# A change to a kernel

A Trainium2 kernel in raw Bass. Each change is traced through the code before it is run; then its result is given, and at the end why.

## The inputs

The reference program's inputs, by name, type and shape:

~~~text
x: float32 [1, 256, 512]
ctx_512: float32 [1, 4096, 128]
L0_xattn_Wq: float32 [2048, 512]
L0_xattn_w_kc_q: float32 [16, 128, 384]
L0_xattn_w_kc_kv: float32 [16, 128, 128]
L0_xattn_W_qr: float32 [16, 384, 64]
L0_xattn_W_kr: float32 [16, 128, 64]
L0_xattn_Wo: float32 [512, 2048]
L0_attn_ln_w: float32 [512]
L0_attn_ln_b: float32 [512]
L0_attn_W_in: float32 [512, 1536]
L0_attn_W_out: float32 [512, 512]
L0_ffn_w1: float32 [1408, 512]
L0_ffn_w2: float32 [512, 1408]
L0_ffn_w3: float32 [1408, 512]
~~~

## The kernel

This version passes the check below. Parts that the changes do not touch are left out, as marked.

~~~python
import concourse.bass as bass
from concourse import mybir
from contextlib import ExitStack
TOK = 256
TT = TOK // 128
DM = 512
DK = DM // 128
KEYS = 4096
DC = 128
XH = 16
HK = 128
DCQ = 384
QC = DCQ // 128
RR = 64
AH = 16
DH = DM // AH
ROT = DH // 2
HPG = 128 // DH
FG = DM // 128
FF = 1408
FC = FF // 128
EPS = 1e-5
MAGIC = 12582912.0
def program(nc, x_in, ctxT, kcos, ksin, qcos, qsin, wq, wkcq, wqr, wkr, wkv, wo,
            ln_w, ln_b, w_q, w_k, w_v, w_out, acos, asin, w1, w2, w3, out):
    f32, f32r, bf16, f16 = mybir.dt.float32, mybir.dt.float32r, mybir.dt.bfloat16, mybir.dt.float16
    ALU, ACT, AX = mybir.AluOpType, mybir.ActivationFunctionType, mybir.AxisListType
    KB = 1024
    EXLAG, LOLAG, AVLAG, CXLAG = 8, 16, 24, 32
    TURN, LAST = 48, 6
    KSCALE, QSCALE, PSCALE = 2.0 ** 15, 2.0 ** 15, 2.0 ** 15
    TINY = 1e-30
    NCH = KEYS // 512
    SPLIT_STEPS = (12, 14, 16, 17, 18, 19, 20, 21)
    PRODUCT_STEPS = (18, 19, 20, 21, 22, 23)
    EARLY = NCH
    KEY_STEP = (0, 3, 5, 7, 8, 10, 11, 12)
    HIGH_FIRST = (0, 3, 6, NCH)
    LOW_FIRST = (0, 2, 4, NCH)
    STEPS = XH + 6
    QKV_BANK = ((4, 2, 3), (5, 6, 3))
    HPARTS = ((0, 6 * 128), (6 * 128, FF))
    ASCALE = float(DH) ** -0.5
    WPIECES = 8
    UNITS = AH // 2
    ctx = ExitStack()
    with ctx:
        A = 16512
        B = A + 64 * KB
        C = B + 32 * KB
        D = C + 32 * KB
        EF = D + 32 * KB
        G = EF + 28 * KB
        def at(name, offset, shape, dt=f32):
            return nc.alloc_sbuf_tensor_at(name, shape, dt, offset=offset)
        WQG = 4
# ... lines 57 to 69 left out
        VH = at("VH", A + 48 * KB, [128, KEYS // 128, 128], f16)
        VL = at("VL", A + 56 * KB, [128, KEYS // 128, 128], f16)
        KH = at("KH", B + 16 * KB, [128, KEYS], f16)
        KL = at("KL", B + 24 * KB, [128, KEYS], f16)
        split = at("split", C, [128, 4, 16, 2, 128], f16)
        QF = at("QF", D, [128, XH, TOK])
# ... lines 76 to 82 left out
        wo_lo = [at(f"wo_lo{k}", o, [128, XH // 2, DM], f32r) for k, o in enumerate((B, D + 16 * KB))]
        wo_hi = at("wo_hi", A, [128, XH, DM], f32r)
        winq_sb = at("winq_sb", C, [128, DK, DM])
        wink_sb = at("wink_sb", C + 8 * KB, [128, DK, DM])
        winv_sb = at("winv_sb", EF, [128, DK, DM])
        wout_sb = at("wout_sb", D, [128, FG, DM])
        h1 = at("h1", A + 54 * KB, [128, TT, DM])
        z1 = at("z1", A + 58 * KB, [128, TT, DM])
        kT = at("kT", D + 16 * KB, [128, FG, TOK])
        v_sb = at("v_sb", C + 16 * KB, [128, TT, DM])
        qT = at("qT", EF + 16 * KB, [128, TT, FG, 128])
        qkn = at("qkn", EF + 20 * KB, [128, TT, 2, DM])
        prob = at("prob", C, [128, 4, 2, TT, TOK])
        pT = at("pT", B + 23 * KB, [128, 4, TT, TOK])
        arz = at("arz", EF + 24 * KB, [128, 2, TOK])
        w1_sb = at("w1_sb", A + 32 * KB, [128, DK * FF])
        w3_sb = at("w3_sb", A, [128, DK * FF])
        w2_sb = at("w2_sb", B, [128, FC * DM])
        w1b = at("w1b", EF, [128, DK * FF], bf16)
        w3b = at("w3b", A + 32 * KB, [128, DK * FF], bf16)
        w2b = at("w2b", A + 43 * KB, [128, FC * DM], bf16)
        h2 = at("h2", C, [128, TT, DM])
        h2b = at("h2b", C + 4 * KB, [128, TT, DM], bf16)
        h2T = at("h2T", C + 6 * KB, [128, TT, DM], bf16)
# ... lines 107 to 111 left out
        def small(name, shape, dt=f32):
            size = 4 if dt == f32 or dt == f32r else 2
            for n in shape[1:]:
                size *= n
            t = at(name, off[0], shape, dt)
            off[0] += (size + 31) // 32 * 32
            return t
# ... lines 119 to 124 left out
        ident = small("ident", [128, 128])
        ones = small("ones", [128, 128])
# ... lines 127 to 129 left out
        cT = small("cT", [128, FG, TOK])
# ... lines 131 to 167 left out
        warm = small("warm", [128, 3])
        acs = small("acs", [128, TT, 2, ROT])
        assert off[0] <= 229344, off[0]
        ps = ctx.enter_context(nc.psum_tensor("ps", [128, 8 * 512], f32))
        def bank(n, a=0, b=512):
            return ps[:, n * 512 + a:n * 512 + b]
        def sem(name):
            return ctx.enter_context(nc.semaphore(name))
        aav_done = sem("aav_done")
        aexp_done = sem("aexp_done")
        anm_done = sem("anm_done")
        ao_done = sem("ao_done")
        apT_done = sem("apT_done")
        ascore_done = sem("ascore_done")
        av_done = sem("av_done")
        acc_copied = sem("acc_copied")
        cT_done = sem("cT_done")
        const_done = sem("const_done")
        const_step = sem("const_step")
# ... lines 187 to 249 left out
        v_copied = sem("v_copied")
# ... lines 251 to 260 left out
        wmean_done = sem("wmean_done")
# ... lines 262 to 266 left out
        wsum_done = sem("wsum_done")
# ... lines 268 to 284 left out
        def wait(eng, sem, value):
            if not isinstance(value, int) or value > 0:
                eng.wait_ge(sem, value)
        def attention_loop(eng, step, start, end):
            for s in range(TURN - 16 + start, TURN):
                step(0, s)
            for s in range(TURN):
                step(1, s)
            with eng.Fori(2, LAST) as i:
                for s in range(TURN):
                    step(i, s)
            for s in range(end):
                step(LAST, s)
        def global_step(i, s):
            return TURN * (i - 1) + 16 + s
        def active(i, s, lag):
            return not isinstance(i, int) or lag <= global_step(i, s) < 16 * XH + lag
        def row_of(i, s, lag):
            r = (s - lag) // 8
            return 6 * i + r - 4, r % 6
        def wq_pair(w, q):
            first = 2 * q % WQG * HK
            return w[:, 2 * q // WQG % 2, :, first:first + 2 * HK]
        def score_bank(s):
            r, c = s // 8, s % 8 // 2
            return (r + 2 + c) % 3 * 2
        def last_turn(i):
            return isinstance(i, int) and i == LAST
        def absorbed(a):
            return bank(6, TOK, 2 * TOK) if a == 0 else bank(7, 0, TOK)
        def split_slot(r, half):
            return r % 2 * 2 + half
        def wo_part(w, h):
            return w[h // (XH // 2)][:, h % (XH // 2), :]
        block = ctx.enter_context(nc.Block())
        @block.sync
        def _(sp):
            def load_wq(g):
                if g >= 2:
                    sp.wait_ge(qhk_done, 2 * (g - 1))
                sp.dma_start(wq_sb[:, g % 2], wq[g]).then_inc(wq_in[g], 16)
            def load_wkcq(g):
                if g >= 2:
                    sp.wait_ge(qbig_done, 4 * (g - 1))
                sp.dma_start(wkcq_sb[:, g % 2], wkcq[:, g * WQG:(g + 1) * WQG, :]).then_inc(wkcq_in[g], 16)
            def load_ctx(n):
                if n >= 4:
                    sp.wait_ge(kr_done, n - 3)
                blk = slice(n * 512, (n + 1) * 512)
                s = stage[:, n % 4]
                sp.dma_start(keys[:, blk], ctxT[:, blk]).then_inc(ctx_in[n % 4], 16)
                sp.dma_start(s[0:64, 0], ctxT[64:128, blk]).then_inc(ctx_in[n % 4], 16)
                sp.dma_start(s[64:128, 0], ctxT[0:64, blk]).then_inc(ctx_in[n % 4], 16)
                sp.dma_start(s[:, 1], kcos[:, blk]).then_inc(ctx_in[n % 4], 16)
                sp.dma_start(s[:, 2], ksin[:, blk]).then_inc(ctx_in[n % 4], 16)
            def load_wqr(k):
                part = slice(k * XH // 4 * QC, (k + 1) * XH // 4 * QC)
                sp.dma_start(wqr_sb[:, 0, part], wqr[:, 0, part]).then_inc(wqr_in[k], 16)
                sp.dma_start(wqr_sb[:, 1, part], wqr[:, 1, part]).then_inc(wqr_in[k], 16)
# ... lines 344 to 377 left out
            for k in range(4):
                heads = slice(k * XH // 4, (k + 1) * XH // 4)
                sp.dma_start(wkv_sb[:, heads, :], wkv[:, heads, :]).then_inc(wkv_in, 16)
            sp.wait_ge(qpart_done, XH)
            sp.dma_start(lnp[:, 0], ln_w).then_inc(lnp_in, 16)
# ... lines 383 to 385 left out
            def turn_row(r):
                for c in range(4):
                    sp.wait_ge(lo_done, 2 * r + c // 2 + 1)
                    if r > 0:
                        sp.wait_ge(av_done, 8 * (r - 1) + 2 * c + 2)
                    part = split[:, split_slot(r, c // 2), c % 2 * 8:c % 2 * 8 + 8]
                    sp.dma_start_transpose(pT16[:, c].rearrange("p b x q -> p (b x) q"),
                                           part.rearrange("p b x k -> p (b x k)")).then_inc(pt_in[c], 16)
# ... lines 394 to 411 left out
        def _(pool):
            nc.gpsimd.memset(ident[:, :], 0.0).then_inc(const_step, 1)
            nc.gpsimd.memset(identb[:, :], 0.0).then_inc(const_step, 1)
            pool.wait_ge(const_step, 2)
            for m in (ident, identb):
                nc.gpsimd.affine_select(out=m[:, :], in_=m[:, :], compare_op=ALU.not_equal, fill=1.0, base=0,
                                        pattern=[[-1, 128]], channel_multiplier=1).then_inc(const_done, 1)
            nc.gpsimd.memset(ones[:, :], 1.0).then_inc(const_done, 1)
            nc.gpsimd.memset(eps[:, :], EPS).then_inc(const_done, 1)
            def query_sum(h):
                if 0 <= h < XH:
                    pool.wait_ge(qrot_done, 5 * (h + 1))
                    nc.gpsimd.tensor_tensor(qrope[:, h % 4], qrope[:, h % 4], qrot[:, h % 2],
                                            ALU.add).then_inc(qrope_done, 1)
            for p in range(STEPS):
                query_sum(p - 2)
                if p in KEY_STEP:
# ... lines 429 to 431 left out
                    key = keys[:, n * 512:(n + 1) * 512]
                    nc.gpsimd.tensor_tensor(key, key, s[:, 1], ALU.mult).then_inc(kmul_done, 1)
                    nc.gpsimd.tensor_tensor(s[:, 0], s[:, 0], s[:, 2], ALU.mult).then_inc(kmul_done, 1)
            def head_queries(h):
                k = (h + 2) % 3
                pool.wait_ge(qfac_done, 1 if h < 2 else 2)
                wait(pool, scores_done, 8 * (h - 2))
                nc.gpsimd.tensor_scalar(qscaled[:, :], QF[:, h, :], qfac[:, h:h + 1], None, ALU.mult).then_inc(qscaled_done, 1)
                nc.gpsimd.tensor_copy(qback[:, k:k + 1], qunscale[:, h:h + 1]).then_inc(qcur_done, 1)
                pool.wait_ge(qscaled_done, h)
                nc.gpsimd.tensor_copy(qcur[:, k, 0], qscaled[:, :]).then_inc(qcur_done, 1)
                pool.wait_ge(qcur_done, 3 * h - 1)
                nc.gpsimd.tensor_tensor(qcur[:, k, 1], qscaled[:, :], qcur[:, k, 0], ALU.subtract).then_inc(qcur_done, 1)
                pool.wait_ge(qcur_done, 3 * h)
            def context_row(row):
                pool.wait_ge(acc_copied, row + 1)
                nc.gpsimd.tensor_tensor(ctx_rows[:, row, :], acc[:, row % 2, 0], acc[:, row % 2, 1], ALU.add)\
                    .then_inc(ctxc_done, 1)
            pool.wait_ge(qhk_done, XH // 2)
            for h in range(1, 3):
                head_queries(h)
            for row in range(2 * XH):
                if row % 2 == 1 and row // 2 + 3 < XH:
                    head_queries(row // 2 + 3)
                context_row(row)
            pool.wait_ge(xo_done, TT)
            for t in range(TT):
                pool.wait_ge(z_done, TT + 2 * t + 1)
                nc.gpsimd.tensor_tensor(x_sb[:, t, :], x_sb[:, t, :], h1[:, t, :], ALU.add).then_inc(x2_done, 1)
            def weight_magic(j, wf):
                pool.wait_ge(wscale_done, j + 1)
                for k in range(WPIECES):
                    part = slice(k * DK * FF // WPIECES, (k + 1) * DK * FF // WPIECES)
                    nc.gpsimd.tensor_scalar(wf[:, part], wf[:, part], wscale[:, j:j + 1], MAGIC, ALU.mult, ALU.add)\
                        .then_inc(wmagic_done, 1)
            def weight_round(j, wf, wb):
                for k in range(WPIECES):
                    part = slice(k * DK * FF // WPIECES, (k + 1) * DK * FF // WPIECES)
                    pool.wait_ge(wmagic_done, WPIECES * j + k + 1)
                    nc.gpsimd.tensor_scalar(wb[:, part], wf[:, part], -MAGIC, 1.0, ALU.add, ALU.mult)\
                        .then_inc(wround_done, 1)
# ... lines 473 to 486 left out
        def _(pe):
            def transposes(dst, src, n, idn=ident):
                for c in range(n):
                    last = nc.tensor.transpose(dst[:, c * 128:(c + 1) * 128], src[:, c * 128:(c + 1) * 128], idn[:, :])
                return last
            def token_transposes(src, first, count):
                for t in range(TT):
                    for c in range(DK):
                        o = ps[:, first * 512 + c * TOK + t * 128:first * 512 + c * TOK + t * 128 + 128]
                        last = nc.tensor.transpose(o, src[:, t, c * 128:(c + 1) * 128], ident[:, :])
                last.then_inc(count, 1)
            def keep_busy(n, b):
                for _ in range(n):
                    nc.tensor.matmul(bank(b), identb[:, :], identb[:, 0:1].broadcast_to([128, 512]),
                                     start=True, stop=True)
            pe.wait_ge(const_done, 4)
            keep_busy(14, 2)
            def value_product(n):
                if n == 0:
                    pe.wait_ge(wkv_in, 64)
                    pe.wait_ge(row_copied, 8 * XH)
                pe.wait_ge(ctxc_done, 4 * n + 4)
                wait(pe, ctxl_lo_done, n - 1)
                for a in range(2):
                    last = nc.tensor.matmul(bank(n % 2, a * TOK, (a + 1) * TOK), wkv_sb[:, 2 * n + a, :],
                                            ctx_c[:, 2 * n + a, :], start=True, stop=True)
                last.then_inc(ctxl_ps, 1)
            def output_product(t, h):
                if t == 0:
                    pe.wait_ge(wo_lo_done, h + 1)
                    pe.wait_ge(ctxl_lo_done, h // 2 + 1)
                tok = slice(t * 128, (t + 1) * 128)
                nc.tensor.matmul(bank(2 + t), ctxl_hi[:, h, tok], wo_hi[:, h, :], start=(h == 0), stop=False)
                nc.tensor.matmul(bank(2 + t), ctxl_hi[:, h, tok], wo_part(wo_lo, h), start=False, stop=False)
                last = nc.tensor.matmul(bank(2 + t), ctxl_lo[:, h, tok], wo_hi[:, h, :], start=False, stop=(h == XH - 1))
                if h == XH - 1:
                    last.then_inc(xo_done, 1)
# ... lines 524 to 575 left out
            def query_total(k):
                heads = ((0, 2), (2, XH))[k]
                pe.wait_ge(qtotal_done, k + 1)
                if k == 1:
                    pe.wait_ge(qpart_done, XH)
                nc.tensor.matmul(bank((1, 7)[k], 0, heads[1] - heads[0]), ones[:, :], qtotal[:, heads[0]:heads[1]],
                                 start=True, stop=True).then_inc(qtotal_ps, 1)
            pe.wait_ge(z_done, TT)
            token_transposes(z0, 0, zT_done)
            for p in range(STEPS):
# ... lines 586 to 622 left out
                if n >= 0 and n % 2 == 0 and n < XH:
                    if n == 0:
                        pe.wait_ge(wkr_in, 32)
                    pe.wait_ge(qr_copied, n // 2 + 1)
                    wait(pe, qpart_done, n)
                    for a in range(2):
                        part = slice(a * RR, (a + 1) * RR)
# ... lines 630 to 640 left out
            for first in (0, XH // 2):
                for t in range(TT):
                    for h in range(len(PRODUCT_STEPS) if t == 0 and first == 0 else first, first + XH // 2):
                        output_product(t, h)
                        if first == 0 and t == 1 and h == 1:
                            value_product(XH // 2 - 1)
            def tile_transposes(src, b, count, idn=ident):
                transposes(bank(b), src, DK).then_inc(count, 1)
            def weight_sum(j, dst):
                pe.wait_ge(wtot_done, j + 1)
                nc.tensor.matmul(dst, ones[:, :], wtot[:, j:j + 1], start=True, stop=True).then_inc(wsum_done, 1)
            def project(t, j, chunks=range(DK)):
                w = (wink_sb, winq_sb, winv_sb)[j]
                pe.wait_ge(win_in, 48)
                for c in chunks:
                    if j == 0:
                        pe.wait_ge(hTn_done, t * DK + c + 1)
                    last = nc.tensor.matmul(bank(QKV_BANK[t][j]), hTn[:, c, t * 128:(t + 1) * 128], w[:, c, :],
                                            start=(c == 0), stop=(c == DK - 1))
                if c == DK - 1:
                    last.then_inc(qkv_done, 1)
# ... lines 662 to 672 left out
            for t in range(TT):
# ... lines 674 to 678 left out
                if t == 0:
                    pe.wait_ge(v_copied, 1)
                    project(1, 2, range(DK // 2))
            project(1, 2, range(DK // 2, DK))
            def head_scores(v):
                g, first = v // 2, v % 2 * 2
                if v == 0:
                    pe.wait_ge(qkn_done, 2 * TT)
                    pe.wait_ge(kT_done, TT)
                    pe.wait_ge(qT_done, TT)
                if v == 1:
                    pe.wait_ge(wmean_done, 1)
                wait(pe, aexp_done, 4 * (v - 1))
                for t in range(TT):
                    for x in range(2):
                        part = slice((first + x) * DH, (first + x + 1) * DH)
                        last = nc.tensor.matmul(bank(4 + v % 2 * 2 + x, t * TOK, (t + 1) * TOK), qT[part, t, g, :],
                                                kT[part, g, :], start=True, stop=True, tile_position=((first + x) * DH, 0))
                last.then_inc(ascore_done, 1)
            def head_transposes(v):
                for x in range(2):
                    pe.wait_ge(aexp_done, 4 * v + 2 * x + 2)
                    wait(pe, pT_done[x], v)
                    for k in range(TT):
                        for t in range(TT):
                            o = (k * TT + t) * 128
                            last = nc.tensor.transpose(bank(x, o, o + 128), prob[:, v % 4, x, t, k * 128:(k + 1) * 128],
                                                       ident[:, :])
                    last.then_inc(apT_done, 1)
            def head_products(v):
                g, first = v // 2, v % 2 * 2
                wait(pe, cT_done, v - 1)
                if v == 0:
                    pe.wait_ge(v_copied, 2)
                if v in (0, 4):
                    pe.wait_ge(wmean_done, v // 4 + 2)
                for x in range(2):
                    pe.wait_ge(pT_done[x], v + 1)
                o = (2 + v % 2) * 512 + g % 2 * TOK
                for k in range(TT):
                    for x in range(2):
                        a = first + x
                        nc.tensor.matmul(ps[a * DH:(a + 1) * DH, o:o + TOK],
                                         v_sb[:, k, (4 * g + a) * DH:(4 * g + a + 1) * DH], pT[:, a, k, :],
                                         start=(k == 0), stop=(k == TT - 1), tile_position=(0, a * DH))
                    for x in range(2):
                        a = 2 - first + x
                        last = nc.tensor.matmul(ps[a * DH:(a + 1) * DH, o:o + TOK], ones[:, 0:DH], pT[:, first + x, k, :],
                                                start=(k == 0), stop=(k == TT - 1), tile_position=(0, a * DH))
                last.then_inc(aav_done, 1)
            head_scores(0)
            head_scores(1)
            for v in range(UNITS):
                head_transposes(v)
                if v + 2 < UNITS:
                    head_scores(v + 2)
                if v == 0:
                    weight_sum(1, bank(2, 0, 1))
                if v == 4:
                    pe.wait_ge(cT_done, 3)
                    weight_sum(2, bank(2, 0, 1))
                if v >= 1:
                    head_products(v - 1)
            head_products(UNITS - 1)
            pe.wait_ge(wout_in, 16)
            for t in range(TT):
                pe.wait_ge(x2_done, t + 1)
                nc.tensor.matmul(bank(6 + t), ident[:, :], x_sb[:, t, :], start=True, stop=False)
                for g in range(FG):
                    if t == 0:
                        pe.wait_ge(cT_done, 2 * g + 2)
                    last = nc.tensor.matmul(bank(6 + t), cT[:, g, t * 128:(t + 1) * 128], wout_sb[:, g, :],
                                            start=False, stop=(g == FG - 1))
                last.then_inc(ao_done, 1)
            def quantised_transposes(t):
                pe.wait_ge(h2b_done, t + 1)
                for c in range(DK):
                    last = nc.tensor.transpose(bank(6 + t).bitcast(bf16)[:, c * 128:(c + 1) * 128],
                                               h2b[:, t, c * 128:(c + 1) * 128], identb[:, :])
                last.then_inc(h2T_ps, 1)
            def hidden_transposes(t):
                for k, (a, b) in enumerate(HPARTS):
                    pe.wait_ge(hb_done, 2 * t + k + 1)
                    wait(pe, hT_done, 2 * (t - 1) + k + 1)
                    for c in range(a // 128, b // 128):
                        o = bank(6 + k).bitcast(bf16)[:, c * 128 - a:(c + 1) * 128 - a]
                        last = nc.tensor.transpose(o, hb[:, t, c * 128:(c + 1) * 128], identb[:, :])
                    last.then_inc(hT_ps, 1)
# ... lines 767 to 802 left out
        def _(act):
            def root(count, tiles=slice(0, TT)):
                act.wait_ge(var_done, count)
                nc.scalar.activation(sd[:, tiles], mv[:, tiles, 1], ACT.Sqrt, bias=eps[:, 0:1]).then_inc(sd_done, 1)
# ... lines 807 to 811 left out
            def key_high(n):
                act.wait_ge(kscale_done, 1)
                key = slice(n * 512, (n + 1) * 512)
                nc.scalar.activation(KH[:, key], keys[:, key], ACT.Identity, scale=kscale[:, 0:1]).then_inc(kh_done, 1)
            for p in range(STEPS):
# ... lines 817 to 821 left out
                if n >= 0 and n % 2 == 0 and n < XH:
                    act.wait_ge(qabs_done, n // 2 + 1)
                    for a in range(2):
                        nc.scalar.activation(QF[:, n + a, :], absorbed(a), ACT.Copy).then_inc(qf_done, 1)
                        wait(act, qpart_done, n + a)
                        nc.scalar.activation(qabsolute[:, :], absorbed(a), ACT.Abs, accum_out=qpart[:, n + a:n + a + 1])\
                            .then_inc(qpart_done, 1)
                n = p - 5
                if n >= 0 and n % 2 == 0 and n < XH:
                    act.wait_ge(qr_done, n + 2)
                    wait(act, qabs_done, n // 2 - 1)
                    nc.scalar.activation(qrT[:, n // 2 % 2, :], bank(6, 0, TOK), ACT.Copy).then_inc(qr_copied, 1)
                if p - 2 in KEY_STEP:
# ... lines 835 to 847 left out
            def context_high(n):
                act.wait_ge(ctxl_ps, n + 1)
                nc.scalar.activation(ctxl_hi[:, 2 * n:2 * n + 2, :].rearrange("p h t -> p (h t)"), bank(n % 2), ACT.Copy)\
                    .then_inc(ctxl_hi_done, 1)
            def output_weight_high(h):
                if h % 4 == 0:
                    act.wait_ge(wo_in[h // 4], 64)
                if h in (0, XH // 2):
                    act.wait_ge(lo_done, 4 * XH - 4 if h == 0 else 4 * XH - 2)
                nc.scalar.activation(wo_hi[:, h, :], wo_part(wo_sb, h), ACT.Copy).then_inc(wo_hi_done, 1)
            def accumulator_copy(row, par):
                act.wait_ge(av_done, 8 * row + 8)
                wait(act, ctxc_done, row - 1)
                nc.scalar.activation(acc[:, par].rearrange("p x q -> p (x q)"), bank(6 + par, 0, 256), ACT.Identity,
                                     scale=unscale[:, 0:1]).then_inc(acc_copied, 1)
            def attention_step(i, s):
# ... lines 864 to 874 left out
                if s % 8 in (3, 4) and active(i, s, EXLAG):
# ... lines 876 to 881 left out
                    for c in range(2 * half, 2 * half + 2):
                        wait(act, pt_in[c], 16 * (row - 1))
                    nc.scalar.activation(split[:, split_slot(r, half), :, 0, :], rows[:, k, half * 2048:(half + 1) * 2048].rearrange(
                        "p (b k) -> p b k", k=128), ACT.Identity, scale=rz[:, k:k + 1]).then_inc(hi_done, 1)
# ... lines 886 to 895 left out
            def scale_shift(t):
                act.wait_ge(zT_done, 2 + t)
                act.wait_ge(lnp_in, 64)
                for c in range(DK):
                    nc.scalar.activation(hTn[:, c, t * 128:(t + 1) * 128], bank(t, c * 128, (c + 1) * 128), ACT.Identity,
                                         bias=lnp[:, 1, c:c + 1], scale=lnp[:, 0, c:c + 1]).then_inc(hTn_done, 1)
            def abs_sum(j, c):
                wf, loaded = ((w1_sb, w1_in), (w3_sb, w3_in), (w2_sb, w2_in))[j]
                if c == 0:
                    act.wait_ge(loaded, 16)
                wait(act, junk_done, 4 * j + c)
                n = wf.shape[1] // 4
                nc.scalar.activation(junk[:, 0:n], wf[:, c * n:(c + 1) * n], ACT.Abs,
                                     accum_out=wpart[:, j, c:c + 1]).then_inc(junk_done, 1)
            def natural_copy(t, j):
                act.wait_ge(qkv_done, 3 * t + j + 1)
                nc.scalar.activation(qkn[:, t, j, :], bank(QKV_BANK[t][j]), ACT.Copy).then_inc(qkn_done, 1)
            def transposed_copies(t):
                act.wait_ge(qkT_done, 2 * t + 2)
                nc.scalar.activation(qT[:, t, :, :].rearrange("p g t -> p (g t)"), bank(2), ACT.Copy, scale=ASCALE)\
                    .then_inc(qT_done, 1)
# ... lines 917 to 933 left out
            transposed_copies(1)
            nc.scalar.activation(warm[:, 1:2], ones[:, 0:1], ACT.Exp).then_inc(warm_done, 1)
            abs_sum(1, 3)
            def exponentials(v):
                act.wait_ge(anm_done, v + 1)
                wait(act, apT_done, 2 * (v - 3))
                for x in range(2):
                    for t in range(TT):
                        k = 2 * x + t
                        nc.scalar.activation(prob[:, v % 4, x, t, :], bank(4 + v % 2 * 2 + x, t * TOK, (t + 1) * TOK),
                                             ACT.Exp, bias=anm[:, v, k:k + 1]).then_inc(aexp_done, 1)
            def probabilities_out(v):
                act.wait_ge(apT_done, 2 * v + 2)
                wait(act, aav_done, v - 1)
                nc.scalar.activation(pT[:, v % 2 * 2 + 1].rearrange("p k t -> p (k t)"), bank(1), ACT.Copy)\
                    .then_inc(pT_done[1], 1)
            exponentials(0)
            for v in range(UNITS):
                if v + 1 < UNITS:
                    exponentials(v + 1)
                probabilities_out(v)
                if v < 4:
                    abs_sum(2, v)
            def residual_copy(t):
                nc.scalar.activation(x_sb[:, t, :], bank(6 + t), ACT.Copy).then_inc(x3_done, 1)
            root(7, slice(0, 1))
            residual_copy(0)
            act.wait_ge(h2T_ps, 1)
            nc.scalar.activation(h2T[:, 0, :], bank(6).bitcast(bf16)[:, 0:DM], ACT.Copy).then_inc(h2T_done, 1)
            root(8, slice(1, 2))
            residual_copy(1)
            nc.scalar.activation(warm[:, 2:3], ones[:, 0:1], ACT.Silu).then_inc(warm_done, 1)
            for t in range(TT):
                act.wait_ge(up1_done, t + 1)
                act.wait_ge(cw_done, t + 1)
                nc.scalar.activation(gate[:, t, :], ps[:, 0:FF], ACT.Silu, scale=cw[:, 0, t:t + 1]).then_inc(gate_done, 1)
                if t == 0:
                    act.wait_ge(h2T_ps, 2)
                    nc.scalar.activation(h2T[:, 1, :], bank(7).bitcast(bf16)[:, 0:DM], ACT.Copy).then_inc(h2T_done, 1)
            for t in range(TT):
                for k, (a, b) in enumerate(HPARTS):
# ... lines 975 to 977 left out
        def _(dve):
            chain = [0]
            def link(ins):
                chain[0] += 1
                ins.then_inc(dve_chain, 1)
                dve.wait_ge(dve_chain, chain[0])
            roots, variances = [0], [0]
            def layernorm(src, dst, first=0, end=TT, in_psum=None, copied=None):
                tiles = slice(first, end)
                for t in range(first, end):
                    nc.vector.bn_stats(st[:, t, :], src[:, t, :] if in_psum is None else in_psum).then_inc(dve_chain, 1)
                chain[0] += end - first
                dve.wait_ge(dve_chain, chain[0])
# ... lines 991 to 1016 left out
            def context_low(n):
                dve.wait_ge(ctxl_hi_done, n + 1)
                pair = slice(2 * n, 2 * n + 2)
                nc.vector.tensor_tensor(ctxl_lo[:, pair, :].rearrange("p h t -> p (h t)"), bank(n % 2),
                                        ctxl_hi[:, pair, :].rearrange("p h t -> p (h t)").bitcast(f32),
                                        ALU.subtract).then_inc(ctxl_lo_done, 1)
            def output_weight_low(h):
                dve.wait_ge(wo_hi_done, h + 1)
                nc.vector.tensor_tensor(wo_part(wo_lo, h), wo_part(wo_sb, h), wo_hi[:, h, :].bitcast(f32),
                                        ALU.subtract).then_inc(wo_lo_done, 1)
            def row_scale(row, k):
                dve.wait_ge(exp_done, 2 * row + 2)
                nc.vector.tensor_scalar(zsum[:, k:k + 1], zpart[:, k, 0:1], zpart[:, k, 1:2], 1.0 / PSCALE, ALU.add, ALU.mult)\
                    .then_inc(zsum_done, 1)
                dve.wait_ge(zsum_done, row + 1)
                nc.vector.reciprocal(rz[:, k:k + 1], zsum[:, k:k + 1]).then_inc(rz_done, 1)
            def key_scale():
                dve.wait_ge(kabs_done, NCH)
                link(nc.vector.tensor_reduce(ksum[:, :], kpart[:, :], AX.X, ALU.add))
                link(nc.vector.tensor_scalar(kinv[:, :], ksum[:, :], TINY, 1.0 / KSCALE, ALU.max, ALU.mult))
                nc.vector.reciprocal(kscale[:, :], kinv[:, :]).then_inc(kscale_done, 1)
                nc.vector.tensor_scalar(unscale[:, :], kinv[:, :], 1.0 / PSCALE, None, ALU.mult).then_inc(kscale_done, 1)
                dve.wait_ge(kscale_done, 2)
            def query_part(k):
                heads = slice(*((0, 2), (2, XH))[k])
                dve.wait_ge(qpart_done, (2, XH)[k])
                nc.vector.tensor_scalar(qtotal[:, heads], qpart[:, heads], kinv[:, 0:1], None, ALU.mult).then_inc(qtotal_done, 1)
            def query_factor(k):
                a, b = ((0, 2), (2, XH))[k]
                dve.wait_ge(qtotal_ps, k + 1)
                link(nc.vector.tensor_scalar(qunscale[:, a:b], bank((1, 7)[k], 0, b - a), TINY, 1.0 / QSCALE, ALU.max, ALU.mult))
                link(nc.vector.reciprocal(qrec[:, a:b], qunscale[:, a:b]))
                nc.vector.tensor_scalar(qfac[:, a:b], qrec[:, a:b], kinv[:, 0:1], None, ALU.mult).then_inc(qfac_done, 1)
# ... lines 1050 to 1085 left out
            def key_low(n):
                key = slice(n * 512, (n + 1) * 512)
                dve.wait_ge(kh_done, n + 1)
                nc.vector.scalar_tensor_tensor(out=KL[:, key], in0=keys[:, key], scalar=kscale[:, 0:1], in1=KH[:, key],
                                               op0=ALU.mult, op1=ALU.subtract).then_inc(kl_done, 1)
            for p in range(STEPS):
                h = p - 2
                if 0 <= h < XH:
                    if h == 0:
                        dve.wait_ge(qtab_in, 32)
                    dve.wait_ge(qbig_done, h + 1)
                    wait(dve, qr_done, h - 3)
                    wait(dve, qrope_done, h - 1)
                    o = (2 + h % 2 * 2) * 512
                    nc.vector.tensor_tensor(qrope[:, h % 4], ps[:, o:o + QC * TOK], qcos_sb[:, :], ALU.mult)\
# ... lines 1101 to 1144 left out
            def rotate(t, j):
                dve.wait_ge(qkn_done, 2 * t + j + 1)
                wait(dve, rot_done, 2 * t + j)
                src = qkn[:, t, j, :].rearrange("p (h d) -> p h d", d=DH)[:, :, 0:ROT]
                cos = acs[:, t, 0, :].unsqueeze(1).broadcast_to([128, AH, ROT])
                a = rot_tmp[:, 0:AH * ROT].rearrange("p (h d) -> p h d", d=ROT)
                b = rot_tmp[:, AH * ROT:2 * AH * ROT].rearrange("p (h d) -> p h d", d=ROT)
                nc.vector.tensor_tensor(a, src, cos, ALU.mult).then_inc(dve_chain, 1)
                for e in range(2):
                    sin = acs[:, t, 1, e::2].unsqueeze(1).broadcast_to([128, AH, ROT // 2])
                    nc.vector.tensor_tensor(b[:, :, e::2], src[:, :, 1 - e::2], sin, ALU.mult).then_inc(dve_chain, 1)
                chain[0] += 3
                dve.wait_ge(dve_chain, chain[0])
                nc.vector.tensor_tensor(src, a, b, ALU.add).then_inc(rot_done, 1)
            def value_copies(t):
                dve.wait_ge(qkv_done, 3 * t + 3)
                nc.vector.tensor_copy(v_sb[:, t, :], bank(QKV_BANK[t][2])).then_inc(v_copied, 1)
            def weight_total(j):
                dve.wait_ge(junk_done, 4 * j + 4)
                nc.vector.tensor_reduce(wtot[:, j:j + 1], wpart[:, j, :], AX.X, ALU.add).then_inc(wtot_done, 1)
            def weight_scale(j, src):
                dve.wait_ge(wsum_done, j + 1)
                nc.vector.tensor_scalar(wmean[:, j:j + 1], src, 1.0 / (FF * DM), EPS, ALU.mult, ALU.max)\
                    .then_inc(wmean_done, 1)
                dve.wait_ge(wmean_done, j + 1)
                nc.vector.reciprocal(wscale[:, j:j + 1], wmean[:, j:j + 1]).then_inc(wscale_done, 1)
            def key_copies(t):
                dve.wait_ge(qkT_done, 2 * t + 1)
                nc.vector.tensor_copy(kT[:, :, t * 128:(t + 1) * 128], bank(t).rearrange("p (g k) -> p g k", g=FG))\
                    .then_inc(kT_done, 1)
# ... lines 1175 to 1183 left out
            def maxima(v):
                dve.wait_ge(ascore_done, v + 1)
                b = 4 + v % 2 * 2
                src = ps[:, b * 512:(b + 2) * 512].rearrange("p (a k) -> p a k", a=4)
                nc.vector.tensor_reduce(anm[:, v, :], src, AX.X, ALU.max, negate=True).then_inc(anm_done, 1)
            def probabilities_out(v):
                dve.wait_ge(apT_done, 2 * v + 1)
                wait(dve, aav_done, v - 1)
                nc.vector.tensor_copy(pT[:, v % 2 * 2].rearrange("p k t -> p (k t)"), bank(0)).then_inc(pT_done[0], 1)
            def context_out(v):
                g, own, other = v // 2, v % 2 * 64, 64 - v % 2 * 64
                o = (2 + v % 2) * 512 + g % 2 * TOK
                dve.wait_ge(aav_done, v + 1)
                link(nc.vector.reciprocal(arz[own:own + 64, v % 2, :], ps[other:other + 64, o:o + TOK]))
                nc.vector.tensor_tensor(cT[own:own + 64, g, :], ps[own:own + 64, o:o + TOK], arz[own:own + 64, v % 2, :],
                                        ALU.mult).then_inc(cT_done, 1)
            def clip(j, wb):
                dve.wait_ge(wround_done, WPIECES * (j + 1))
                nc.vector.tensor_scalar(wb[:, :], wb[:, :], 1.0, -1.0, ALU.min, ALU.max).then_inc(wclip_done, 1)
            value_copies(1)
            maxima(0)
            maxima(1)
            weight_total(1)
            for v in range(UNITS):
                probabilities_out(v)
                if v in (0, 4):
                    weight_scale(v // 4 + 1, bank(2, 0, 1))
                if v + 2 < UNITS:
                    maxima(v + 2)
                if v == 3:
                    weight_total(2)
                if v == 5:
                    clip(0, w1b)
                if v >= 1:
                    context_out(v - 1)
            context_out(UNITS - 1)
            clip(1, w3b)
            clip(2, w2b)
            def quantise(src, dst, dequant, t, done):
                link(nc.vector.tensor_reduce(amax[:, t:t + 1], src, AX.X, ALU.max, apply_absolute_value=True))
                link(nc.vector.tensor_scalar(dequant, amax[:, t:t + 1], EPS, 1.0 / 127.0, ALU.max, ALU.mult))
                link(nc.vector.reciprocal(qscale[:, t:t + 1], dequant))
                link(nc.vector.tensor_scalar(src, src, qscale[:, t:t + 1], MAGIC, ALU.mult, ALU.add))
                nc.vector.tensor_scalar(dst, src, MAGIC, 127.0, ALU.subtract, ALU.min).then_inc(done, 1)
            for t in range(TT):
                dve.wait_ge(ao_done, t + 1)
                layernorm(x_sb, h2, t, t + 1, bank(6 + t), x3_done)
                dve.wait_ge(z_done, 3 * TT + t + 1)
# ... lines 1232 to 1234 left out
            for t in range(TT):
                dve.wait_ge(gate_done, t + 1)
                def largest(n):
                    a, b = n * 512, min((n + 1) * 512, FF)
                    dve.wait_ge(hmid_done, 3 * t + n + 1)
                    nc.vector.tensor_reduce(hmax[:, t, n:n + 1], hmid[:, t, a:b], AX.X, ALU.max,
                                            apply_absolute_value=True).then_inc(dve_chain, 1)
# ... lines 1242 to 1252 left out
                link(nc.vector.tensor_scalar(hdq[:, t:t + 1], amax[:, t:t + 1], EPS, 1.0 / 127.0, ALU.max, ALU.mult))
                nc.vector.reciprocal(qscale[:, t:t + 1], hdq[:, t:t + 1]).then_inc(hscale_done, 1)
                dve.wait_ge(hscale_done, t + 1)
                for k, (a, b) in enumerate(HPARTS):
# ... lines 1257 to 1268 left out
_WEIGHTS = ["ctxT", "kcos", "ksin", "qcos", "qsin", "wq", "wkcq", "wqr", "wkr", "wkv", "wo", "ln_w", "ln_b",
            "w_q", "w_k", "w_v", "w_out", "acos", "asin", "w1", "w2", "w3"]
def _rotation(length, dim):
    import numpy as np
    power = np.arange(0, dim, 2, dtype=np.float32) / np.float32(dim)
    inv = np.float32(1.0) / np.power(10000.0, power.astype(np.float64)).astype(np.float32)
    f = np.arange(length, dtype=np.float32)[:, None] * inv[None, :]
    f = np.repeat(f, 2, axis=-1).astype(np.float64)
    return np.cos(f).astype(np.float32), np.sin(f).astype(np.float32)
def _chunks(w):
    return w.reshape(-1, 128, w.shape[1]).transpose(1, 0, 2)
def kernel(x, ctx_512, L0_xattn_Wq, L0_xattn_w_kc_q, L0_xattn_w_kc_kv, L0_xattn_W_qr, L0_xattn_W_kr, L0_xattn_Wo,
# ... lines 1281 to 1295 left out
    as_ = as_ * np.tile(np.array([-1, 1], np.float32), ROT // 2)
# ... lines 1297 to 1318 left out
    args = [nc.dram_tensor("in_x", arrays["in_x"].shape, mybir.dt.float32, kind="ExternalInput").ap()]
    for name in _WEIGHTS:
        arrays[name] = np.ascontiguousarray(laid[name])
        args.append(nc.dram_tensor(name, arrays[name].shape, mybir.dt.float32, kind="ExternalInput").ap())
    args.append(nc.dram_tensor("out", (TOK, DM), mybir.dt.float32, kind="ExternalOutput").ap())
# ... lines 1324 to 1327 left out
~~~

## The check

Each version is built for the chip and then run in the instruction-level simulator with its race detector on. The run must end, and the outputs must be finite and agree with the reference within bounds. A version can fail by a data race, a semaphore race, a deadlock, NaN or inf, wrong values, a read of memory that it has not written, or a refusal by the build. The simulator fills memory that was never written with NaN and refuses most reads of bytes that still belong to an earlier tile. The race detector takes semaphore waits and drains, with what follows from them, as order. Queue order serves between TensorE's matmuls and transposes, except in the row-tile case below; on another engine it does not order a compute instruction's write after an earlier compute instruction's read, whatever the distance. It also counts as data races, when nothing orders them, two engines on one PSUM bank and 32-partition quadrant, reads included; two matmuls from different row tiles of one tiling mode into one bank and quadrant; and two Pool instructions in which different Q7 cores both read or both write the same 16 partitions, the cores being counted from each operand's start partition. A wait on an engine's compute instruction covers its earlier compute instructions. Most reads of SBUF or PSUM bytes last written under another tensor's name are refused, padding included.

## Change 1, to the kernel above

~~~diff
--- before.py
+++ after.py
@@ -89,12 +89,13 @@
         h1 = at("h1", A + 54 * KB, [128, TT, DM])
         z1 = at("z1", A + 58 * KB, [128, TT, DM])
         kT = at("kT", D + 16 * KB, [128, FG, TOK])
-        v_sb = at("v_sb", C + 16 * KB, [128, TT, DM])
+        v_ones = at("v_ones", C + 16 * KB, [128, TT, AH, DH + 1])
+        ctx_tok = at("ctx_tok", C + 21 * KB, [128, TT, DM])
         qT = at("qT", EF + 16 * KB, [128, TT, FG, 128])
         qkn = at("qkn", EF + 20 * KB, [128, TT, 2, DM])
         prob = at("prob", C, [128, 4, 2, TT, TOK])
         pT = at("pT", B + 23 * KB, [128, 4, TT, TOK])
-        arz = at("arz", EF + 24 * KB, [128, 2, TOK])
+        arz = at("arz", EF + 24 * KB, [128, TT, AH])
         w1_sb = at("w1_sb", A + 32 * KB, [128, DK * FF])
         w3_sb = at("w3_sb", A, [128, DK * FF])
         w2_sb = at("w2_sb", B, [128, FC * DM])
@@ -174,6 +175,9 @@
         def sem(name):
             return ctx.enter_context(nc.semaphore(name))
         aav_done = sem("aav_done")
+        ones_col = sem("ones_col")
+        ctx_tok_done = sem("ctx_tok_done")
+        ctx_tok_ps = sem("ctx_tok_ps")
         aexp_done = sem("aexp_done")
         anm_done = sem("anm_done")
         ao_done = sem("ao_done")
@@ -455,6 +459,7 @@
                     head_queries(row // 2 + 3)
                 context_row(row)
             pool.wait_ge(xo_done, TT)
+            nc.gpsimd.memset(v_ones[:, :, :, DH:DH + 1], 1.0).then_inc(ones_col, 1)
             for t in range(TT):
                 pool.wait_ge(z_done, TT + 2 * t + 1)
                 nc.gpsimd.tensor_tensor(x_sb[:, t, :], x_sb[:, t, :], h1[:, t, :], ALU.add).then_inc(x2_done, 1)
@@ -707,25 +712,26 @@
                     last.then_inc(apT_done, 1)
             def head_products(v):
                 g, first = v // 2, v % 2 * 2
-                wait(pe, cT_done, v - 1)
+                if first == 0:
+                    wait(pe, cT_done, g - 1)
                 if v == 0:
                     pe.wait_ge(v_copied, 2)
-                if v in (0, 4):
-                    pe.wait_ge(wmean_done, v // 4 + 2)
+                    pe.wait_ge(ones_col, 1)
                 for x in range(2):
                     pe.wait_ge(pT_done[x], v + 1)
-                o = (2 + v % 2) * 512 + g % 2 * TOK
-                for k in range(TT):
-                    for x in range(2):
-                        a = first + x
-                        nc.tensor.matmul(ps[a * DH:(a + 1) * DH, o:o + TOK],
-                                         v_sb[:, k, (4 * g + a) * DH:(4 * g + a + 1) * DH], pT[:, a, k, :],
-                                         start=(k == 0), stop=(k == TT - 1), tile_position=(0, a * DH))
-                    for x in range(2):
-                        a = 2 - first + x
-                        last = nc.tensor.matmul(ps[a * DH:(a + 1) * DH, o:o + TOK], ones[:, 0:DH], pT[:, first + x, k, :],
-                                                start=(k == 0), stop=(k == TT - 1), tile_position=(0, a * DH))
+                    for t in range(TT):
+                        o = t * HPG * (DH + 1) + (first + x) * (DH + 1)
+                        for k in range(TT):
+                            last = nc.tensor.matmul(bank(2 + g % 2, o, o + DH + 1),
+                                                    pT[:, first + x, k, t * 128:(t + 1) * 128],
+                                                    v_ones[:, k, 4 * g + first + x, :], start=(k == 0), stop=(k == TT - 1))
                 last.then_inc(aav_done, 1)
+            def context_transposes(g):
+                pe.wait_ge(ctx_tok_done, g + 1)
+                for t in range(TT):
+                    last = nc.tensor.transpose(bank(2 + g % 2, t * 128, (t + 1) * 128), ctx_tok[:, t, g * 128:(g + 1) * 128],
+                                               ident[:, :])
+                last.then_inc(ctx_tok_ps, 1)
             head_scores(0)
             head_scores(1)
             for v in range(UNITS):
@@ -733,10 +739,11 @@
                 if v + 2 < UNITS:
                     head_scores(v + 2)
                 if v == 0:
-                    weight_sum(1, bank(2, 0, 1))
-                if v == 4:
-                    pe.wait_ge(cT_done, 3)
-                    weight_sum(2, bank(2, 0, 1))
+                    weight_sum(1, bank(2, 504, 505))
+                if v == 3:
+                    weight_sum(2, bank(2, 505, 506))
+                if v >= 3 and v % 2 == 1:
+                    context_transposes((v - 3) // 2)
                 if v >= 1:
                     head_products(v - 1)
             head_products(UNITS - 1)
@@ -745,8 +752,10 @@
                 pe.wait_ge(x2_done, t + 1)
                 nc.tensor.matmul(bank(6 + t), ident[:, :], x_sb[:, t, :], start=True, stop=False)
                 for g in range(FG):
+                    if t == 0 and g == FG - 1:
+                        context_transposes(g)
                     if t == 0:
-                        pe.wait_ge(cT_done, 2 * g + 2)
+                        pe.wait_ge(cT_done, g + 1)
                     last = nc.tensor.matmul(bank(6 + t), cT[:, g, t * 128:(t + 1) * 128], wout_sb[:, g, :],
                                             start=False, stop=(g == FG - 1))
                 last.then_inc(ao_done, 1)
@@ -952,8 +961,10 @@
                 if v + 1 < UNITS:
                     exponentials(v + 1)
                 probabilities_out(v)
-                if v < 4:
-                    abs_sum(2, v)
+                if v == 0:
+                    abs_sum(2, 0)
+                if v < 3:
+                    abs_sum(2, v + 1)
             def residual_copy(t):
                 nc.scalar.activation(x_sb[:, t, :], bank(6 + t), ACT.Copy).then_inc(x3_done, 1)
             root(7, slice(0, 1))
@@ -1158,7 +1169,8 @@
                 nc.vector.tensor_tensor(src, a, b, ALU.add).then_inc(rot_done, 1)
             def value_copies(t):
                 dve.wait_ge(qkv_done, 3 * t + 3)
-                nc.vector.tensor_copy(v_sb[:, t, :], bank(QKV_BANK[t][2])).then_inc(v_copied, 1)
+                nc.vector.tensor_copy(v_ones[:, t, :, 0:DH], bank(QKV_BANK[t][2]).rearrange("p (h d) -> p h d", d=DH))\
+                    .then_inc(v_copied, 1)
             def weight_total(j):
                 dve.wait_ge(junk_done, 4 * j + 4)
                 nc.vector.tensor_reduce(wtot[:, j:j + 1], wpart[:, j, :], AX.X, ALU.add).then_inc(wtot_done, 1)
@@ -1190,13 +1202,17 @@
                 dve.wait_ge(apT_done, 2 * v + 1)
                 wait(dve, aav_done, v - 1)
                 nc.vector.tensor_copy(pT[:, v % 2 * 2].rearrange("p k t -> p (k t)"), bank(0)).then_inc(pT_done[0], 1)
-            def context_out(v):
-                g, own, other = v // 2, v % 2 * 64, 64 - v % 2 * 64
-                o = (2 + v % 2) * 512 + g % 2 * TOK
-                dve.wait_ge(aav_done, v + 1)
-                link(nc.vector.reciprocal(arz[own:own + 64, v % 2, :], ps[other:other + 64, o:o + TOK]))
-                nc.vector.tensor_tensor(cT[own:own + 64, g, :], ps[own:own + 64, o:o + TOK], arz[own:own + 64, v % 2, :],
-                                        ALU.mult).then_inc(cT_done, 1)
+            def context_out(g):
+                dve.wait_ge(aav_done, 2 * g + 2)
+                src = bank(2 + g % 2, 0, TT * HPG * (DH + 1)).rearrange("p (t h d) -> p t h d", t=TT, d=DH + 1)
+                heads = slice(g * HPG, (g + 1) * HPG)
+                link(nc.vector.reciprocal(arz[:, :, heads], src[:, :, :, DH]))
+                nc.vector.tensor_tensor(ctx_tok[:, :, g * 128:(g + 1) * 128].rearrange("p t (h d) -> p t h d", d=DH),
+                                        src[:, :, :, 0:DH], arz[:, :, heads].unsqueeze(3).broadcast_to([128, TT, HPG, DH]),
+                                        ALU.mult).then_inc(ctx_tok_done, 1)
+            def context_copy(g):
+                dve.wait_ge(ctx_tok_ps, g + 1)
+                nc.vector.tensor_copy(cT[:, g, :], bank(2 + g % 2, 0, TOK)).then_inc(cT_done, 1)
             def clip(j, wb):
                 dve.wait_ge(wround_done, WPIECES * (j + 1))
                 nc.vector.tensor_scalar(wb[:, :], wb[:, :], 1.0, -1.0, ALU.min, ALU.max).then_inc(wclip_done, 1)
@@ -1206,19 +1222,23 @@
             weight_total(1)
             for v in range(UNITS):
                 probabilities_out(v)
-                if v in (0, 4):
-                    weight_scale(v // 4 + 1, bank(2, 0, 1))
+                if v in (0, 3):
+                    weight_scale(v // 3 + 1, bank(2, 504 + v // 3, 505 + v // 3))
                 if v + 2 < UNITS:
                     maxima(v + 2)
-                if v == 3:
+                if v == 2:
                     weight_total(2)
                 if v == 5:
                     clip(0, w1b)
-                if v >= 1:
-                    context_out(v - 1)
-            context_out(UNITS - 1)
-            clip(1, w3b)
+                if v >= 3 and v % 2 == 1:
+                    context_copy((v - 3) // 2)
+                if v >= 2 and v % 2 == 0:
+                    context_out(v // 2 - 1)
+                if v == 6:
+                    clip(1, w3b)
+            context_out(FG - 1)
             clip(2, w2b)
+            context_copy(FG - 1)
             def quantise(src, dst, dequant, t, done):
                 link(nc.vector.tensor_reduce(amax[:, t:t + 1], src, AX.X, ALU.max, apply_absolute_value=True))
                 link(nc.vector.tensor_scalar(dequant, amax[:, t:t + 1], EPS, 1.0 / 127.0, ALU.max, ALU.mult))
~~~

### Trace

1. Hunks in order.
- Layout: `v_sb` becomes `v_ones` [128, 2, 16, 33] at C + 16 KB. `ctx_tok` is new at C + 21 KB. `arz` becomes [128, 2, 16].
- Semaphores: `ones_col`, `ctx_tok_done`, `ctx_tok_ps` are new.
- Pool: a memset of column DH of `v_ones` after `xo_done`.
- PE `head_products`: `pT` becomes stationary and `v_ones` moving, output in bank 2 + g%2. The `wmean_done` wait goes, and the `cT_done` wait is per group. `context_transposes` is new, in the same bank.
- PE loop: `weight_sum(1)` to bank 2 column 504, `weight_sum(2)` to column 505 at v == 3, without its `cT_done` wait. Transposes run at v = 3, 5, 7.
- PE output: `cT_done` is counted per group, with group 3's transposes inside t == 0.
- ACT: the `abs_sum(2, ·)` calls move one unit earlier.
- DVE: `value_copies` writes `v_ones`. `context_out(g)` and `context_copy(g)` replace the per-unit form. `weight_scale(2)` moves to v = 3, `weight_total(2)` to v = 2, `clip(1)` to v = 6.

2. Layout. `v_ones` takes 2·16·33·4 = 4224 bytes, from C + 16 KB to C + 20.125 KB. `ctx_tok` takes 4 KB up to C + 25 KB. `prob` takes 4·2·2·256·4 = 16 KB, ending at C + 16 KB, so these three do not meet. `arz` is 128 bytes at EF + 24 KB inside the old `qkn[:, 1, 0]`, whose readers precede `aav_done` through PE's queue. Tensors of lines 107 to 111 are unseen and may also lie in C; nothing is concluded from them.

3. Is every byte of `v_ones` written before PE reads it? Columns 0..31 come from `value_copies`, awaited by `pe.wait_ge(v_copied, 2)`. Column 32 comes from the Pool memset, awaited by `pe.wait_ge(ones_col, 1)`. The memset follows `xo_done`, by which time the attention that used `split` is over. Both writes use the name `v_ones`. Closed.

4. Is the new product right? Stationary `pT[:, a, k, t*128:(t+1)*128]` is keys by tokens; moving is keys by 33; the output is 128 tokens by 33. Columns o = 132t + 33a reach 264 at most. Each group's k = 0 with `start` is followed directly by its k = 1, so no other `first_mm` can clear the bits between them, the hazard the Trainium skill's PSUM page describes. Column 32 is the row sum. Closed.

5. Are the DVE operands legal? `context_out` has one PSUM input and one SBUF broadcast input, and writes f32 to SBUF. `reciprocal` reads [128, 2, 4] at stride 33. Both fit. `link` waits before `arz` is used. Closed.

6. Does a wait cycle arise? PE v = 3: `weight_sum(2)` needs `wtot_done` 3, from DVE v = 2, which needs `junk_done` 12, from ACT `abs_sum(2, 3)` at v = 2 after `probabilities_out(2)`, which needs `apT_done` 6 from PE v = 2. `context_transposes(0)` needs `ctx_tok_done` 1 from DVE v = 2, which needs `aav_done` 2 from PE v = 2. `head_products(4)` at PE v = 5 needs `cT_done` 1 from DVE v = 3. At the end, group 3's transposes need `ctx_tok_done` 4, which needs `aav_done` 8. No cycle in the printed lines.

7. Removed wait at v = 0. Does anything hold `head_products(0)` behind `weight_scale(1)`? PE v = 0 issues `weight_sum(1, bank(2, 504, 505))`. DVE v = 0 runs `probabilities_out(0)`, then `weight_scale(1)`, which reads bank 2. At PE v = 1, `head_products(0)` writes bank 2 columns 0 to 263. Its waits are `v_copied` 2, `ones_col` 1, and both `pT_done` at 1. DVE's `pT_done[0]` increment comes before the `weight_scale(1)` read, so it does not cover it.

8. Earlier PE waits at v = 1: `head_transposes(1)` needs `aexp_done` 6 and 8 and `pT_done` 1; `head_scores(3)` needs `aexp_done` 8. `aexp_done` 8 goes back to `anm_done` 2, that is `maxima(1)`, also before the read. The deleted `pe.wait_ge(wmean_done, v // 4 + 2)` was the line that ordered this. A DVE read and a PE write of bank 2, all quadrants, are unordered. Different columns do not help: the Trainium skill's PSUM page says two engines on one bank and quadrant collide whatever the address.

9. `weight_sum(2)` at PE v = 3. Is it behind `context_out(0)`, which reads bank 2 at DVE v = 2 after `aav_done` 2? It waits for `wtot_done` 3, incremented by `weight_total(2)` earlier in DVE's v = 2 than `context_out(0)`. `head_transposes(3)` needs `pT_done` 3, from `probabilities_out(2)`, also earlier. `aexp_done` 16 leads to `anm_done` 4, from DVE v = 1. So the PE write to column 505 may meet DVE's reads of columns 0 to 263. The removed `pe.wait_ge(cT_done, 3)` has no successor here.

10. Next on PE, `context_transposes(0)` writes bank 2 after `pe.wait_ge(ctx_tok_done, 1)`, an increment of DVE v = 2. On DVE v = 3, `weight_scale(2)` reads bank 2 column 505 once `wsum_done` is 3. No wait of PE names `wmean_done` 3. This is a third unordered pair, with real overlap in time possible.

11. Remaining handovers. `context_out(g)` to the transposes is closed by `ctx_tok_done`. Transposes to `context_copy(g)` are closed by `ctx_tok_ps`. `context_copy(g)` to `head_products(2g + 4)` is closed by `wait(pe, cT_done, g - 1)`. In the output loop `pe.wait_ge(cT_done, g + 1)` matches one increment per group. `clip(1, w3b)` waits for `wround_done` 16; the Pool order behind it is partly left out.

12. Weighing. Values, shapes and waits otherwise hold, and no hang shows. The weight sums still share bank 2 with the context products while the waits that separated them are gone. The pair of steps 7 and 8 is met first, and the pairs of steps 9 and 10 follow; all lack a semaphore path on every schedule. The forecast is a data race on PSUM bank 2 between PE and DVE.

Verdict before the run: it fails with a data race (chance of passing: 4 in 100).

### Result

The version failed with a data race.

~~~text
PsumBankConflict: PSUM bank conflict (core 0): DVE READ(ps) and the earlier PE WRITE(ps) both use PSUM bank 2, partitions 0-31, and nothing orders them: the earlier instruction is PE instruction #3211 and engine DVE is only synchronized with PE instructions through #3198.
Prior Instruction I-3087 :  PE Matmult wait:S[pT_done0]>=1 out=[dt.float32@ps_set+1024:[[4096, 128], [1, 33]]] in=[dt.float32@v_ones_85_set:[[1056, 128], [1, 33]], dt.float32@pT_90_set:[[2048, 128], [1, 128]]] start_tensor_calc=True stop_tensor_calc=False tile_size=(128, 128) tile_position=(0, 0) 
Current Instruction I-4759 : DVE TensorScalarPtr wait:S[wsum_done]>=2 out=[dt.float32@wmean_147_set+1:[[3, 128], [1, 1]]] in=[dt.float32@ps_set+1528:[[4096, 128], [1, 1]], 0.0000013871626420454546, 0.00001] op0=AluOpType.mult reverse0=False op1=AluOpType.max reverse1=False apply_transpose=False is_tensor_scalar_addr=False is_scalar_tensor_tensor=False is_tensor_tensor_scan=False negate_second_output=False  update:S[wmean_done]++1
Prior Instruction Traceback:
  File 
~~~

## Trying a fix

Steps 7 and 8: PE #3211 is `head_products(0)`, and DVE I-4759 is `weight_scale(1)` reading element 1528, bank 2 column 504; DVE is synchronized only through #3198. The traceback is cut. Steps 9 and 10 need waits too: `wmean_done` 3, `ctx_tok_done` 1.

~~~diff
--- before.py
+++ after.py
@@ -718,4 +718,5 @@
                     pe.wait_ge(v_copied, 2)
                     pe.wait_ge(ones_col, 1)
+                    pe.wait_ge(wmean_done, 2)
                 for x in range(2):
                     pe.wait_ge(pT_done[x], v + 1)
@@ -742,5 +743,7 @@
                     weight_sum(1, bank(2, 504, 505))
                 if v == 3:
+                    pe.wait_ge(ctx_tok_done, 1)
                     weight_sum(2, bank(2, 505, 506))
+                    pe.wait_ge(wmean_done, 3)
                 if v >= 3 and v % 2 == 1:
                     context_transposes((v - 3) // 2)
~~~

PE now leaves bank 2 alone until each DVE read of it is over: both weight means and `context_out(0)`. No cycle arises: `wmean_done` 2 follows `weight_sum(1)`, `ctx_tok_done` 1 needs only `aav_done` 2, and `wmean_done` 3 needs `weight_sum(2)` and `head_transposes(3)`, both issued earlier. The remaining risk is a hidden fault in left-out lines: a tensor sharing `ctx_tok`'s bytes, or a count of `cT_done`. A pass is likely. Chance of passing: 81 in 100.

The patched version passed the check.

The patched version passed the check but was not run on a chip. The patch cures the fault: PE really waits for DVE's reads of bank 2. It gives up PE's running ahead of `weight_scale(1)`, `context_out(0)` and `weight_scale(2)`; the wait for `wmean_done` 3 also holds back `head_products(2)`, which writes bank 3. Neither edit was tested alone. False in the forecast: "`ctx_tok_done` 1 needs only `aav_done` 2"; in DVE's order it also needs `apT_done` 5, `ascore_done` 5 and `junk_done` 12.

## Why change 1 failed

The deciding rule is in the Trainium skill's PSUM page: two engines may not use one bank and quadrant at once, whatever the columns. The check asks for order even where the two would not overlap in time. In the kernel before change 1, `wmean_done` 2 and 3 held `head_products(0)` and `head_products(4)` behind the reads of the two sums, and `cT_done` 3 held `weight_sum(2)` behind DVE's earlier reads.

On a chip nothing in the code prevents overlap; overlapped, the page gives `PSUM_COLLISION` and wrong data. Not run.

The trace in hindsight. Steps 7 and 8 decided it.

Step 7 is false where "`head_products(0)` writes bank 2 columns 0 to 263": it writes heads 0 and 1 only, columns 0 to 65 and 132 to 197. Step 1's "calls move one unit earlier" is false for `abs_sum(2, 0)`, which stays at v = 0; only c = 1 to 3 move.

The other two pairs, steps 9 and 10, follow from the code, but the failing run stopped before showing them. The patched version keeps both in bank 2 and orders them with `ctx_tok_done` 1 and `wmean_done` 3. Its pass also supports the no-cycle finding of step 6, and no fault from the lines that step 2 left open showed in that run.

To carry over. When a change deletes a wait between two engines or moves a small result to spare columns of a shared PSUM bank, check that the two engines' accesses to one bank and quadrant, reads included, stay ordered by semaphore waits or drains, directly or through another engine. An increment that the earlier engine makes before its access does not cover that access. Separate columns give no order.
